# Hand-synchronised pre-LN linear attention and routed MoE kernel: new PSUM bank layout, matmul group ends, input semaphores and constant setup

A Trainium2 kernel in raw Bass, reviewed for correctness before it was run.

## The reference

~~~python
import numpy as np
import jax
import jax.numpy as jnp
def _softmax(x, axis=-1):
    return jax.nn.softmax(x, axis=axis)
def _gelu(x):
    return jax.nn.gelu(x, approximate=True)
def _silu(x):
    return jax.nn.silu(x)
def _sigmoid(x):
    return jax.nn.sigmoid(x)
def _layernorm(x, axis=-1, eps=1e-05):
    m = jnp.mean(x, axis=axis, keepdims=True)
    v = jnp.var(x, axis=axis, keepdims=True)
    return (x - m) / jnp.sqrt(v + eps)
def _scatter_add(tgt, idx, src, axis=0):
    return tgt.at[idx].add(src)
def _segment_sum(src, seg, n):
    return jax.ops.segment_sum(src, seg, n)
kernel_name = 'mk_seq_preln_d1_jaxref_r8_4b14d4'
def setup_inputs(seed: int=0):
    np.random.seed(seed)
    _w = jnp.asarray
    def _L0_attn_setup():
        import jax, jax.numpy as jnp
        import numpy as np
        HEADS = 16
        def _fm(t):
            return jax.nn.elu(t) + 1.0
        key = jax.random.key(seed)
        ks = jax.random.split(key, 9)
        B, N, D = (4, 1024, 128)
        s = 1.0 / np.sqrt(D)
        return {'x': jax.random.normal(ks[0], (B, N, D), dtype=jnp.float32), 'wq': jax.random.normal(ks[1], (D, D), dtype=jnp.float32) * s, 'bq': jnp.zeros((D,), dtype=jnp.float32), 'wk': jax.random.normal(ks[2], (D, D), dtype=jnp.float32) * s, 'bk': jnp.zeros((D,), dtype=jnp.float32), 'wv': jax.random.normal(ks[3], (D, D), dtype=jnp.float32) * s, 'bv': jnp.zeros((D,), dtype=jnp.float32), 'wo': jax.random.normal(ks[4], (D, D), dtype=jnp.float32) * s, 'bo': jnp.zeros((D,), dtype=jnp.float32)}
    _L0_attn_in = _L0_attn_setup()
    def _L0_ffn_setup():
        import jax, jax.numpy as jnp
        import numpy as np
        B, S, D, E, F = (2, 256, 128, 8, 512)
        key = jax.random.key(seed)
        ks = jax.random.split(key, 4)
        return {'hidden_states': jax.random.normal(ks[0], (B, S, D), dtype=jnp.float32), 'Wr': jax.random.normal(ks[1], (D, E), dtype=jnp.float32) * (1.0 / np.sqrt(D)), 'W1': jax.random.normal(ks[2], (E, D, F), dtype=jnp.float32) * (1.0 / np.sqrt(D)), 'b1': jnp.zeros((E, F), dtype=jnp.float32), 'W2': jax.random.normal(ks[3], (E, F, D), dtype=jnp.float32) * (1.0 / np.sqrt(F)), 'b2': jnp.zeros((E, D), dtype=jnp.float32)}
    _L0_ffn_in = _L0_ffn_setup()
    _d = {'L0_attn_x': _L0_attn_in['x'], 'L0_attn_wq': _L0_attn_in['wq'], 'L0_attn_bq': _L0_attn_in['bq'], 'L0_attn_wk': _L0_attn_in['wk'], 'L0_attn_bk': _L0_attn_in['bk'], 'L0_attn_wv': _L0_attn_in['wv'], 'L0_attn_bv': _L0_attn_in['bv'], 'L0_attn_wo': _L0_attn_in['wo'], 'L0_attn_bo': _L0_attn_in['bo'], 'L0_ffn_Wr': _L0_ffn_in['Wr'], 'L0_ffn_W1': _L0_ffn_in['W1'], 'L0_ffn_b1': _L0_ffn_in['b1'], 'L0_ffn_W2': _L0_ffn_in['W2'], 'L0_ffn_b2': _L0_ffn_in['b2']}
    _x0 = _d['L0_attn_x']
    _d['L0_attn_x'] = jax.random.normal(jax.random.fold_in(jax.random.key(seed), 1), (4, 512, 128), dtype=_x0.dtype)
    del _x0
    return _d
def reference(L0_attn_x, L0_attn_wq, L0_attn_bq, L0_attn_wk, L0_attn_bk, L0_attn_wv, L0_attn_bv, L0_attn_wo, L0_attn_bo, L0_ffn_Wr, L0_ffn_W1, L0_ffn_b1, L0_ffn_W2, L0_ffn_b2):
    def _L0_attn_ref(x, wq, bq, wk, bk, wv, bv, wo, bo):
        import jax, jax.numpy as jnp
        import numpy as np
        HEADS = 16
        def _fm(t):
            return jax.nn.elu(t) + 1.0
        B, N, D = x.shape
        H = HEADS
        Dh = D // H
        q = _fm((x @ wq + bq).reshape(B, N, H, Dh))
        k = _fm((x @ wk + bk).reshape(B, N, H, Dh))
        v = (x @ wv + bv).reshape(B, N, H, Dh)
        kv = jnp.einsum('bnhd,bnhe->bhde', k, v)
        z = 1.0 / (jnp.einsum('bnhd,bhd->bnh', q, k.sum(axis=1)) + 1e-06)
        scores = jnp.einsum('bnhd,bhde,bnh->bnhe', q, kv, z)
        out = scores.reshape(B, N, D) @ wo + bo
        return out
    def _L0_ffn_ref(hidden_states, Wr, W1, b1, W2, b2):
        import jax, jax.numpy as jnp
        import numpy as np
        B, S, D, E, F = (2, 256, 128, 8, 512)
        b, s, d = hidden_states.shape
        e = Wr.shape[1]
        x = hidden_states.reshape(b * s, d)
        router_logits = x @ Wr
        router_probs = jax.nn.softmax(router_logits, axis=-1)
        expert_idx = jnp.argmax(router_probs, axis=-1)
        p_max = jnp.max(router_probs, axis=-1, keepdims=True)
        def expert_mlp(w1, bb1, w2, bb2):
            h = jax.nn.gelu(x @ w1 + bb1, approximate=False)
            return h @ w2 + bb2
        outs = jax.vmap(expert_mlp)(W1, b1, W2, b2)
        onehot = jax.nn.one_hot(expert_idx, e, dtype=x.dtype)
        next_states = jnp.einsum('te,etd->td', onehot, outs)
        out = p_max * next_states
        return out.reshape(b, s, d)
    x = L0_attn_x
    x = x + _L0_attn_ref(_layernorm(x, axis=-1), L0_attn_wq, L0_attn_bq, L0_attn_wk, L0_attn_bk, L0_attn_wv, L0_attn_bv, L0_attn_wo, L0_attn_bo)
    x = x + _L0_ffn_ref(_layernorm(x, axis=-1), L0_ffn_Wr, L0_ffn_W1, L0_ffn_b1, L0_ffn_W2, L0_ffn_b2)
    return x
_drawn_inputs = setup_inputs
def setup_inputs(seed=0):
    import zlib
    import numpy as np
    out = dict(_drawn_inputs(seed))
    spreads = {'L0_attn_bq': (0.0, 2.0),
     'L0_attn_bk': (0.0, 2.0),
     'L0_attn_bv': (0.0, 0.1),
     'L0_attn_bo': (0.0, 0.1),
     'L0_ffn_b1': (0.0, 0.314),
     'L0_ffn_b2': (0.0, 0.1)}
    factors = {}
    for name, (base, spread) in spreads.items():
        noise = np.random.default_rng([zlib.crc32(name.encode()), seed]).standard_normal(out[name].shape)
        drawn = base * np.exp(spread * noise) if base else spread * noise
        out[name] = jnp.asarray(drawn.astype(out[name].dtype))
    for name, factor in factors.items():
        out[name] = (out[name] * factor).astype(out[name].dtype)
    return out
~~~

## The kernel before

This version failed with a data race:

~~~text
RaceCondition: Serialization hazard (Pool instruction with Q7 core 0 writing SBUF partitions 32-47 then Pool instruction with Q7 core 2 writing SBUF partitions 32-47): the earlier instruction is Pool instruction #12 and engine Pool is only synchronized with Pool instructions through #8 when the current instruction issues; two Q7 cores both reading, or both writing, the same 16 SBUF partitions at the same time can corrupt data and hang the Pool engine (seen on trn2 hardware). Make the Pool engine wait for the earlier instruction's completion before it issues the current one.
Earlier instruction:
I-245 :  PL Memset out=[dt.float32@part_step_set+65:[[2, 2], [1, 1]]] mode=Const constant=0  update:S[step_s]++1
Current instruction:
I-250 :  PL Memset out=[dt.float32@minus_half_set:[[4, 128], [1, 4]]] mode=Const constant=3204448256  update:S[half_s]++1
~~~

Parts that the change does not touch are left out, as marked.

~~~python
from contextlib import ExitStack
import concourse.bass as bass
from concourse import mybir
F32 = mybir.dt.float32
F16 = mybir.dt.float16
BF16 = mybir.dt.bfloat16
I32 = mybir.dt.int32
U32 = mybir.dt.uint32
ALU = mybir.AluOpType
ACT = mybir.ActivationFunctionType
AX_X = mybir.AxisListType.X
P = 128
HEADS = 16
LN_EPS = 1e-5
DEN_EPS = 1e-6
WARM_START = 14
WARM_ROUTING = 42
WARM_LAST = (2, 6, 4, 24)
def preln_linear_attention_moe(nc, x, wcat, bias, W1, b1, W2, b2, out):
    B, N, D = x.shape
    E, _, F = W1.shape
    assert D == P and N % P == 0 and F % P == 0
    J = N // P
    T = B * J
    TOK = B * N
    HD = D // HEADS
    FC = F // P
    SLOT_TILES = T + E - 1
    RING = 4
    W1_RING = 3
    H_RING = 4
    SHIFT = 7
    MEAN, SCALE, PROB, NUMBER = D, D + 1, D + 2, D + 3
    ROW = D + 4
    REGION = TOK + P
    DE = D + E
    ND = D + HEADS
    VW = E + ND
    CNT = J * E
    SKIP = 2 * TOK
    WQ, WK, WR, WV, WO, WOR, BO = 0, D, 2 * D, 2 * D + E, 3 * D + E, 4 * D + E, 4 * D + 2 * E
    QUAD = 32
    BANK = 512
    assert P == 1 << SHIFT
    with ExitStack() as ctx:
        def sb(name, shape, dt=F32):
            return ctx.enter_context(nc.sbuf_tensor(name, shape, dt))
        def sem(name):
            return ctx.enter_context(nc.semaphore(name))
        rows_dram = nc.dram_tensor("routed_rows", [(E + 1) * REGION, ROW], F32, kind="Internal").ap()
# ... lines 51 to 60 left out
        bias_rows = sb("bias_rows", [P, D + 2 * E], BF16)
        part_step = sb("part_step", [P, 2])
        sel = sb("sel", [P, 4, P], BF16)
        ident = sb("ident", [P, P])
# ... lines 65 to 67 left out
        bo_logits = sb("bo_logits", [P, E])
        head_mask = sb("head_mask", [P, ND])
        before = sb("before", [P, P], F16)
        ones16 = sb("ones16", [P, P], F16)
# ... lines 72 to 85 left out
        xn = sb("xn", [P, T, D])
        xnT = sb("xnT", [P, T, D])
        e_q = sb("e_q", [P, 2, N])
        qT = sb("qT", [P, B, N])
        e_k = sb("e_k", [P, 2 * J, D])
        k_sb = sb("k_sb", [P, T, D])
        v_sb = sb("v_sb", [P, T, VW])
        kvd = sb("kvd", [P, B, ND])
        den = sb("den", [P, T, HEADS])
        zed = sb("zed", [P, T, HEADS])
        sc = sb("sc", [P, T, D])
        scT = sb("scT", [P, T, D])
        x_lg = sb("x_lg", [P, T, E])
        st2 = sb("st2", [P, T, 6])
# ... lines 100 to 129 left out
        hb = sb("hb", [P, H_RING, D])
        tT = sb("tT", [P, RING, P])
        w1_st = sb("w1_st", [P, W1_RING, F])
        hid = sb("hid", [P, 2, FC, P])
        yb = sb("yb", [P, 2, D])
        psum = ctx.enter_context(nc.psum_tensor("psum", [P, 8 * BANK], F32))
        def bank(i, start=0, size=BANK):
            return psum[:, i * BANK + start:i * BANK + start + size]
        xnT_ps = bank(0)
        q_ps = bank(1)
        k_ps = bank(2)
        v_ps = bank(4, -3 * DE, 4 * DE).rearrange("p (j c) -> p j c", c=DE)
        ks_ps = bank(4, 256, ND)
        rk_ps = bank(4, 400, J * E)
        cnt_ps = bank(4, 400 + CNT, E)
        nd_ps = bank(6, -3 * ND, 4 * ND).rearrange("p (j c) -> p j c", c=ND)
        scT_ps = bank(7)
        att_ps = bank(7, -DE, 4 * DE).rearrange("p (j c) -> p j c", c=DE)
        wr_ps = bank(0, 0, E)
        woT_ps = bank(1, 0, P)
        wor_ps = bank(2, 0, E)
        bo_ps = bank(2, E, E)
        warm_ps = bank(5)
        warm2_ps = bank(3)
        tT_ps = [bank(0), bank(1)]
        hid_ps = [bank(2), bank(3)]
        y_ps = [bank(5), bank(6)]
        x_in = [sem(f"x_in{b}") for b in range(B)]
        w_in, bias_in_s = sem("w_in"), sem("bias_in_s")
        b1_in, b2_in, w1_in, w2_in = sem("b1_in"), sem("b2_in"), sem("w1_in"), sem("w2_in")
        pool_set, ident_s, half_s, sel_s, step_s = sem("pool_set"), sem("ident_s"), sem("half_s"), sem("sel_s"), sem("step_s")
        hmask_s, before_s, region_s, tables_s = sem("hmask_s"), sem("before_s"), sem("region_s"), sem("tables_s")
        ones_bf_s, ones16_s, dve_const = sem("ones_bf_s"), sem("ones16_s"), sem("dve_const")
        centre_s, bo_cols_s, wr_mm, woT_mm, wr_s, woT_s, wor_mm, wor_s, bo_s = (
            sem("centre_s"), sem("bo_cols_s"), sem("wr_mm"), sem("woT_mm"), sem("wr_s"), sem("woT_s"), sem("wor_mm"),
            sem("wor_s"), sem("bo_s"))
        bias_ch, bias_done = sem("bias_ch"), sem("bias_done")
        st1_s, mv1_s, ve1_s, rs1_s, nmr1_s, sd1_s = (sem("st1_s"), sem("mv1_s"), sem("ve1_s"), sem("rs1_s"), sem("nmr1_s"),
                                                     sem("sd1_s"))
        xn_s, xnv_s = sem("xn_s"), sem("xnv_s")
        xnT_mm, xnT_s = sem("xnT_mm"), sem("xnT_s")
        q_mm, eq_s, q_s = sem("q_mm"), sem("eq_s"), sem("q_s")
        k_mm, ek_s, k_s, v_mm, v_s = sem("k_mm"), sem("ek_s"), sem("k_s"), sem("v_mm"), sem("v_s")
        ks_mm, kvd_s = sem("ks_mm"), sem("kvd_s")
        nd_mm, den_s, zed_s, sc_s = sem("nd_mm"), sem("den_s"), sem("zed_s"), sem("sc_s")
        scT_mm, scT_s = sem("scT_mm"), sem("scT_s")
        xlg_ch, xlg_s = sem("xlg_ch"), sem("xlg_s")
        att_mm, x1_s, lg_s = sem("att_mm"), sem("x1_s"), sem("lg_s")
        st2_s, mv2_s, ve2_s, rs2_s = sem("st2_s"), sem("mv2_s"), sem("ve2_s"), sem("rs2_s")
        lmax_s, lm_s, pick_s, first_s, onehot_s, total_s = (sem("lmax_s"), sem("lm_s"), sem("pick_s"), sem("first_s"),
                                                            sem("onehot_s"), sem("total_s"))
        lms_s, ex_s, exsum_s, prob_s = sem("lms_s"), sem("ex_s"), sem("exsum_s"), sem("prob_s")
        rk_mm, rkm_s, rank_s, slot_at_s, number_s = sem("rk_mm"), sem("rkm_s"), sem("rank_s"), sem("slot_at_s"), sem("number_s")
        rows_out, pads_out = sem("rows_out"), sem("pads_out")
        cnt_mm, route_ch, tile_expert_s, tile_start_s = (sem("cnt_mm"), sem("route_ch"), sem("tile_expert_s"),
# ... lines 185 to 189 left out
        block = ctx.enter_context(nc.Block())
        x_v = x.rearrange("b (p j) d -> b p j d", j=J)
        out_flat = out.rearrange("b n d -> (b n) d")
        xs = slice(0, D)
        def tiles(b):
            return slice(b * J, (b + 1) * J)
        def tile_values(engine, table, top):
            return nc.values_load_multi_w_load_instructions(
                table[0:1, 0:SLOT_TILES], engines=[engine], min_val=0, max_val=top,
                skip_runtime_bounds_check_because="sums of counts of tokens and tiles, which the shapes bound")[1]
        @block.sync
        def _(sp):
            for h in range(2):
                hs = slice(h * J // 2, (h + 1) * J // 2)
                sp.dma_start(x_sb[:, hs, :], x_v[0][:, hs, :]).then_inc(x_in[0], 16)
            for b in range(1, B):
                sp.dma_start(x_sb[:, tiles(b), :], x_v[b]).then_inc(x_in[b], 16)
            sp.dma_start(b1_sb[:], b1).then_inc(b1_in, 16)
            for h in range(2):
                es = slice(h * E // 2, (h + 1) * E // 2)
                sp.dma_start(w1_sb[:, es, :], W1[es].rearrange("e d f -> d e f")).then_inc(w1_in, 16)
            for c in range(FC):
                sp.dma_start(w2_sb[c][:], W2[:, c * P:(c + 1) * P, :].rearrange("e p d -> p e d")).then_inc(w2_in, 16)
            sp.dma_start(b2_sb[:], b2.rearrange("e d -> (e d)").partition_broadcast(P)).then_inc(b2_in, 16)
            sp.wait_ge(number_s, 2)
            sp.dma_start(rows_dram.rearrange("(r n) c -> r n c", n=REGION)[0:E, REGION - P:, :].rearrange("r p c -> p r c"),
                         pad_rows[:].unsqueeze(1).broadcast_to([P, E, ROW])).then_inc(pads_out, 16)
            sp.wait_ge(tile_start_s, 1)
            at = tile_values(mybir.EngineType.SP, tile_start, (E + 1) * REGION - P)
            sp.wait_ge(pads_out, 16)
            sp.wait_ge(rows_out, 16 * T)
            for i in range(SLOT_TILES):
                sp.dma_start(slot[:, i, :], rows_dram[bass.ds(at[i], P), :]).then_inc(slot_in[i], 16)
            sp.wait_ge(y_out, 16 * SLOT_TILES)
        @block.gpsimd
        def _(pool):
            n = [0]
            def cleared(ins):
                n[0] += 1
                ins.then_inc(pool_set, 1)
                pool.wait_ge(pool_set, n[0])
            def select(t, pattern, cm, op, fill, base=0):
                return pool.affine_select(out=t, in_=t, compare_op=op, fill=fill, base=base, pattern=pattern,
                                          channel_multiplier=cm)
            cleared(pool.memset(ident[:], 0.0))
            select(ident[:], [[-1, P]], 1, ALU.not_equal, 1.0).then_inc(ident_s, 1)
            cleared(pool.memset(part_step[:], -1.0))
            for w in range(4):
                pool.memset(part_step[w * QUAD:w * QUAD + 1, 0:1], 0.0).then_inc(step_s, 1)
                pool.memset(part_step[w * QUAD:w * QUAD + 2, 1:2], 0.0).then_inc(step_s, 1)
            pool.memset(minus_half[:], -0.5).then_inc(half_s, 1)
            pool.wait_ge(ident_s, 1)
            pool.tensor_scalar(centre[:], ident[:], -1.0 / D, None, ALU.add).then_inc(centre_s, 1)
            def ln1(b):
                pool.wait_ge(mv1_s, J * (b + 1))
                pool.tensor_scalar(ve1[:, tiles(b)], mv1[:, tiles(b), 1], LN_EPS, None, ALU.add).then_inc(ve1_s, 1)
                pool.tensor_scalar(nm1[:, tiles(b)], mv1[:, tiles(b), 0], -1.0, None, ALU.mult).then_inc(ve1_s, 1)
                if b == 0:
                    pool.wait_ge(half_s, 1)
                pool.wait_ge(ve1_s, 2 * (b + 1))
                pool.tensor_tensor(rs1[:, tiles(b)], ve1[:, tiles(b)], minus_half[:], ALU.pow).then_inc(rs1_s, 1)
                pool.wait_ge(rs1_s, b + 1)
# ... lines 252 to 261 left out
            def ln2(b):
                if b < B - 1:
                    pool.wait_ge(mv2_s, J * (b + 1))
                    pool.tensor_scalar(ve2[:, tiles(b)], rows[:, tiles(b), SCALE], LN_EPS, None, ALU.add)\
                        .then_inc(ve2_s, 1)
                pool.wait_ge(ve2_s, b + 1)
                pool.tensor_tensor(rows[:, tiles(b), SCALE], ve2[:, tiles(b)], minus_half[:], ALU.pow).then_inc(rs2_s, 1)
            def scatter_rows(b, js):
                pool.wait_ge(slot_at_s, b + 1)
                pool.wait_ge(prob_s, b + 1)
                for j in js:
                    t = b * J + j
                    pool.indirect_dma_start(
                        out=rows_dram, out_offset=bass.IndirectOffsetOnAxis(ap=slot_at[:, t:t + 1].bitcast(U32), axis=0),
                        in_=rows[:, t, :], in_offset=None, bounds_check=(E + 1) * REGION - 1, oob_is_err=False)\
                        .then_inc(rows_out, 16)
            def scatter_output(i):
                pool.wait_ge(y_s, i + 1)
                pool.indirect_dma_start(
                    out=out_flat,
                    out_offset=bass.IndirectOffsetOnAxis(ap=slot[:, i, NUMBER:NUMBER + 1].bitcast(U32), axis=0),
                    in_=slot[:, i, xs], in_offset=None, bounds_check=TOK - 1, oob_is_err=False)\
                    .then_inc(y_out, 16)
            ln1(0)
            cleared(pool.memset(head_mask[:], 1.0))
            hm = head_mask[:, 0:D].rearrange("p (h e) -> p h e", e=HD)
            hs = head_mask[:, D:ND]
            cleared(select(hm, [[-HD, HEADS], [0, HD]], 1, ALU.is_ge, 0.0))
            cleared(select(hs, [[-HD, HEADS]], 1, ALU.is_ge, 0.0))
            ln1(1)
            select(hm, [[HD, HEADS], [0, HD]], -1, ALU.is_ge, 0.0, base=HD - 1).then_inc(hmask_s, 1)
            select(hs, [[HD, HEADS]], -1, ALU.is_ge, 0.0, base=HD - 1).then_inc(hmask_s, 1)
            ln1(2)
            ln1(3)
            pool.tensor_tensor(sd1[:], ve1[:], rs1[:], ALU.mult).then_inc(sd1_s, 1)
            pool.wait_ge(sd1_s, 1)
            cleared(pool.memset(before[:], 1.0))
            select(before[:], [[1, P]], -1, ALU.is_gt, 0.0).then_inc(before_s, 1)
            pool.iota(region[:], pattern=[[0, J], [-1, E]], base=E, channel_multiplier=0,
                      allow_small_or_imprecise_dtypes=True).then_inc(region_s, 1)
            x_logits(0)
            pool.wait_ge(dve_const, 3)
# ... lines 304 to 307 left out
            pool.iota(tile_row0[:], pattern=[[P, SLOT_TILES]], base=E * REGION, channel_multiplier=0,
                      allow_small_or_imprecise_dtypes=True).then_inc(tables_s, 1)
            pool.iota(part_no[:], pattern=[[0, 1]], base=0, channel_multiplier=1,
                      allow_small_or_imprecise_dtypes=True).then_inc(tables_s, 1)
            pool.iota(tile_no[:], pattern=[[1, SLOT_TILES], [0, E - 1]], base=0, channel_multiplier=0,
                      allow_small_or_imprecise_dtypes=True).then_inc(tables_s, 1)
            pool.wait_ge(number_s, 1)
            x_logits(1)
# ... lines 316 to 326 left out
            for i in range(SLOT_TILES):
                scatter_output(i)
        @block.scalar
        def _(act):
            act.dma_start(bias_in[:], bias).then_inc(bias_in_s, 16)
            act.dma_start(w_sb[:], wcat).then_inc(w_in, 16)
            act.preload_act_table(ACT.Exp)
            act.wait_ge(wr_mm, 1)
            act.copy(w_sb[:, WR:WR + E], wr_ps).then_inc(wr_s, 1)
            act.wait_ge(woT_mm, 1)
            act.copy(woT[:], woT_ps).then_inc(woT_s, 1)
            def normalise(b, js):
                act.wait_ge(x_in[b], 32 if b == 0 else 16)
                act.wait_ge(nmr1_s, b + 1)
                for t in [b * J + j for j in js]:
                    act.activation(xn[:, t, :], x_sb[:, t, :], ACT.Identity, bias=nmr1[:, t:t + 1],
                                   scale=rs1[:, t:t + 1]).then_inc(xn_s, 1)
            def copy_xnT(b):
                act.wait_ge(xnT_mm, b + 1)
                act.copy(xnT[:, tiles(b), :], xnT_ps.rearrange("p (j d) -> p j d", j=J)).then_inc(xnT_s, 1)
            def exp_q(b):
                act.wait_ge(q_mm, b + 1)
                act.activation(e_q[:, b % 2, :], q_ps, ACT.Exp, bias=-1.0).then_inc(eq_s, 1)
            def exp_k(b):
                act.wait_ge(k_mm, b + 1)
                act.activation(e_k[:, b % 2 * J:(b % 2 + 1) * J, :], k_ps.rearrange("p (j d) -> p j d", j=J),
                               ACT.Exp, bias=-1.0).then_inc(ek_s, 1)
            def copy_v(b):
                act.wait_ge(v_mm, b + 1)
                act.copy(v_sb[:, tiles(b), 0:DE], v_ps).then_inc(v_s, 1)
            def copy_scT(b):
                act.wait_ge(scT_mm, b + 1)
                act.copy(scT[:, tiles(b), :], scT_ps.rearrange("p (j d) -> p j d", j=J)).then_inc(scT_s, 1)
            def exp_logits(b):
                act.wait_ge(lms_s, b + 1)
                act.activation(ex[:, tiles(b), :], lms[:, tiles(b), :], ACT.Exp).then_inc(ex_s, 1)
            normalise(0, range(J // 2, J))
            act.wait_ge(wor_mm, 1)
            act.copy(w_sb[:, WOR:WOR + E], wor_ps).then_inc(wor_s, 1)
            act.copy(bo_logits[:], bo_ps).then_inc(bo_s, 1)
            copy_xnT(0)
# ... lines 368 to 400 left out
            for i in range(SLOT_TILES):
                if i + 2 < SLOT_TILES:
                    copy_tT(i + 2)
                if i + 1 < SLOT_TILES:
                    gelu(i + 1)
        @block.vector
        def _(dve):
            dve.memset(ones_bf[:], 1.0).then_inc(ones_bf_s, 1)
            dve.memset(sel[:], 0.0).then_inc(sel_s, 1)
            dve.wait_ge(sel_s, 1)
            for w in range(4):
                dve.memset(sel[w * QUAD:(w + 1) * QUAD, w, :], 1.0).then_inc(sel_s, 1)
            def moments1(b):
                for t in range(b * J, (b + 1) * J):
                    if b == 0 and t % 2 == 0:
                        dve.wait_ge(x_in[0], 16 * (t // 2 + 1))
                    elif t % J == 0:
                        dve.wait_ge(x_in[b], 16)
                    dve.bn_stats(st1[:, t, :], x_sb[:, t, :]).then_inc(st1_s, 1)
                for t in range(b * J, (b + 1) * J):
                    dve.wait_ge(st1_s, t + 1)
                    dve.bn_aggr(mv1[:, t, :], st1[:, t, :]).then_inc(mv1_s, 1)
            def bias_parts():
                c = [0]
                def step(ins):
                    c[0] += 1
                    ins.then_inc(bias_ch, 1)
                    dve.wait_ge(bias_ch, c[0])
                dve.wait_ge(bias_in_s, 16)
                step(dve.tensor_scalar(bias_in[0:2 * QUAD, E:E + D], bias_in[0:2 * QUAD, E:E + D], 1.0, None, ALU.add))
                step(dve.tensor_copy(bias_hi[:], bias_in[:]))
                dve.wait_ge(step_s, 8)
                step(dve.scalar_tensor_tensor(out=bias_rest[:], in0=bias_hi[:], scalar=part_step[:, 0:1],
                                              in1=bias_in[:], op0=ALU.mult, op1=ALU.add))
                step(dve.tensor_copy(bias_mid[:], bias_rest[:]))
                dve.scalar_tensor_tensor(out=bias_rows[:], in0=bias_mid[:], scalar=part_step[:, 1:2],
                                         in1=bias_rest[:], op0=ALU.mult, op1=ALU.add).then_inc(bias_done, 1)
            def feature_q(b):
                dve.wait_ge(eq_s, b + 1)
                dve.scalar_tensor_tensor(out=qT[:, b, :], in0=e_q[:, b % 2, :], scalar=1.0, in1=q_ps, op0=ALU.min,
                                         op1=ALU.max).then_inc(q_s, 1)
            def feature_k(b):
                dve.wait_ge(ek_s, b + 1)
                dve.scalar_tensor_tensor(out=k_sb[:, tiles(b), :], in0=e_k[:, b % 2 * J:(b % 2 + 1) * J, :], scalar=1.0,
                                         in1=k_ps.rearrange("p (j d) -> p j d", j=J), op0=ALU.min, op1=ALU.max)\
                    .then_inc(k_s, 1)
            def head_blocks(b):
                dve.wait_ge(ks_mm, b + 1)
                if b == 0:
                    dve.wait_ge(hmask_s, 2)
                dve.tensor_tensor(kvd[:, b, :], ks_ps, head_mask[:], ALU.mult).then_inc(kvd_s, 1)
            def attend(b):
                dve.wait_ge(nd_mm, b + 1)
                dve.tensor_scalar(den[:, tiles(b), :], nd_ps[:, :, D:ND], DEN_EPS, None, ALU.add).then_inc(den_s, 1)
                dve.wait_ge(den_s, b + 1)
                dve.reciprocal(zed[:, tiles(b), :], den[:, tiles(b), :]).then_inc(zed_s, 1)
# ... lines 457 to 461 left out
            def residual(b):
                dve.wait_ge(att_mm, b + 1)
                dve.tensor_tensor(rows[:, tiles(b), xs], att_ps[:, :, xs], x_sb[:, tiles(b), :], ALU.add)\
                    .then_inc(x1_s, 1)
                dve.wait_ge(xlg_s, b + 1)
                dve.tensor_tensor(lg[:, tiles(b), :], att_ps[:, :, D:DE], x_lg[:, tiles(b), :], ALU.add)\
                    .then_inc(lg_s, 1)
            def moments2(b):
                dve.wait_ge(x1_s, b + 1)
                for t in range(b * J, (b + 1) * J):
                    dve.bn_stats(st2[:, t, :], rows[:, t, xs]).then_inc(st2_s, 1)
# ... lines 473 to 475 left out
                if b == B - 1:
                    dve.wait_ge(mv2_s, J * (b + 1))
                    dve.tensor_scalar(ve2[:, tiles(b)], rows[:, tiles(b), SCALE], LN_EPS, None, ALU.add)\
                        .then_inc(ve2_s, 1)
            def route(b):
                ts = tiles(b)
                dve.wait_ge(lg_s, b + 1)
                dve.tensor_reduce(lmax[:, ts], lg[:, ts, :], AX_X, ALU.max).then_inc(lmax_s, 1)
                dve.wait_ge(lmax_s, b + 1)
# ... lines 485 to 496 left out
                dve.wait_ge(onehot_s, b + 1)
                with nc.allow_low_precision(reason="counts up to the tiles of a batch"):
                    dve.tensor_reduce(total[:, b, :], onehot[:, ts, :].rearrange("p j e -> p e j"), AX_X, ALU.add)\
                        .then_inc(total_s, 1)
            def scaled_logits(b):
                ts = tiles(b)
# ... lines 503 to 511 left out
            def slots(b):
                ts = tiles(b)
                dve.wait_ge(rk_mm, b + 1)
                dve.tensor_tensor(rk_m[:, ts, :], rk_ps.rearrange("p (j e) -> p j e", j=J),
                                  onehot[:, ts, :], ALU.mult).then_inc(rkm_s, 1)
                dve.wait_ge(rkm_s, b + 1)
                dve.tensor_reduce(rank[:, ts], rk_m[:, ts, :], AX_X, ALU.add).then_inc(rank_s, 1)
                dve.wait_ge(rank_s, b + 1)
# ... lines 520 to 528 left out
            dve.wait_ge(w_in, 16)
            dve.tensor_copy(bo_cols[:], w_sb[:, BO:BO + 1].broadcast_to([P, P])).then_inc(bo_cols_s, 1)
            dve.memset(ones16[:], 1.0).then_inc(ones16_s, 1)
            dve.memset(v_sb[:, :, DE:VW], 1.0).then_inc(dve_const, 1)
            dve.memset(rows[:, :, D:ROW], 0.0).then_inc(dve_const, 1)
            dve.memset(pad_rows[:], 0.0).then_inc(dve_const, 1)
# ... lines 535 to 574 left out
            dve.wait_ge(cnt_mm, 1)
            cnt = cnt_ps
            step(dve.tensor_scalar(count_up[:], cnt, float(P - 1), None, ALU.add))
            step(dve.tensor_scalar(tiles_e[:], count_up[:], SHIFT, None, ALU.logical_shift_right))
            dve.scalar_tensor_tensor(out=step_e[:, 1, :], in0=cnt[:, 1:E], scalar=float(P - 1 - REGION),
                                     in1=count_up[:, 0:E - 1], op0=ALU.add, op1=ALU.subtract).then_inc(route_ch, 1)
# ... lines 581 to 584 left out
            with nc.allow_low_precision(reason="whole numbers up to the number of experts"):
                dve.tensor_reduce(tile_expert[:, 0:SLOT_TILES], past[:], AX_X, ALU.add).then_inc(tile_expert_s, 1)
            dve.tensor_scalar(last_first[:], count_up[:, 0:1], float(E * REGION - P - (P - 1)), None, ALU.add)\
                .then_inc(route_ch, 1)
            c[0] += 1
# ... lines 590 to 598 left out
            step(dve.tensor_scalar(again[:], again[:], part_no[:], 0.0, ALU.add, ALU.is_lt))
            step(dve.tensor_scalar(skip_row[:], again[:], float(SKIP), None, ALU.mult))
            dve.wait_ge(tile_expert_s, 1)
            expert = tile_values(mybir.EngineType.DVE, tile_expert, E - 1)
# ... lines 603 to 629 left out
                if i + W1_RING < SLOT_TILES:
                    stage_w1(i + W1_RING)
                    normal_rows(i + 3)
                output_rows(i)
        @block.tensor
        def _(pe):
            def normalised_T(b):
                if b == 0:
                    pe.wait_ge(ident_s, 1)
                    pe.wait_ge(wr_s, 1)
                else:
                    pe.wait_ge(xnT_s, b)
                for j in range(J):
                    if b:
                        pe.wait_ge(xn_s, J // 2 + (b - 1) * J + j + 1)
                    elif j < J // 2:
                        pe.wait_ge(xnv_s, j + 1)
                    else:
                        pe.wait_ge(xn_s, j + 1 - J // 2)
                    last = pe.transpose(xnT_ps[:, j * P:(j + 1) * P], xn[:, b * J + j, :], ident[:])
                last.then_inc(xnT_mm, 1)
            def product_ks(b):
                pe.wait_ge(k_s, b + 1)
                pe.wait_ge(v_s, b + 1)
                if b == 0:
                    pe.wait_ge(dve_const, 1)
                else:
                    pe.wait_ge(kvd_s, b)
                for j in range(J):
                    t = b * J + j
                    last = pe.matmul(ks_ps, k_sb[:, t, :], v_sb[:, t, E:VW], start=j == 0, stop=j == J - 1)
                last.then_inc(ks_mm, 1)
            def product_q(b):
                if b == 0:
                    pe.wait_ge(bias_done, 1)
                    pe.wait_ge(sel_s, 5)
                    pe.wait_ge(woT_s, 1)
                else:
                    pe.wait_ge(q_s, b)
                pe.matmul(q_ps, bias_rows[:, E:E + D], sel[:, 0:1, :].broadcast_to([P, J, P]), start=True, stop=False)
                pe.wait_ge(xnT_s, b + 1)
                pe.matmul(q_ps, w_sb[:, WQ:WQ + D], xnT[:, tiles(b), :].rearrange("p j d -> p (j d)"),
                          start=False, stop=True).then_inc(q_mm, 1)
            def product_k(b):
                if b == 0:
                    pe.wait_ge(wor_s, 1)
                    pe.wait_ge(bo_s, 1)
                else:
                    pe.wait_ge(k_s, b)
                pe.matmul(k_ps, sel[:, 1, :], bias_rows[:, E:E + D].unsqueeze(1).broadcast_to([P, J, D]),
                          start=True, stop=False)
                for j in range(J):
                    last = pe.matmul(k_ps[:, j * D:(j + 1) * D], xnT[:, b * J + j, :], w_sb[:, WK:WK + D],
                                     start=False, stop=True)
                last.then_inc(k_mm, 1)
            def product_v(b):
                if b >= 1:
                    pe.wait_ge(v_s, b)
                pe.matmul(v_ps[:, 0:J - 1, :], sel[:, 2, :],
                          bias_rows[:, 0:DE].unsqueeze(1).broadcast_to([P, J - 1, DE]), start=True, stop=False)
                pe.matmul(v_ps[:, J - 1, :], sel[:, 2, :], bias_rows[:, 0:DE], start=True, stop=False)
                for j in range(J):
                    last = pe.matmul(v_ps[:, j, :], xnT[:, b * J + j, :], w_sb[:, WR:WR + DE], start=False, stop=True)
                last.then_inc(v_mm, 1)
            def product_nd(b):
                pe.wait_ge(q_s, b + 1)
                pe.wait_ge(kvd_s, b + 1)
                if b >= 1:
                    pe.wait_ge(sc_s, b)
                for j in range(J):
                    last = pe.matmul(nd_ps[:, j, :], qT[:, b, j * P:(j + 1) * P], kvd[:, b, :], start=True, stop=True)
                last.then_inc(nd_mm, 1)
            def scores_T(b):
                pe.wait_ge(sc_s, b + 1)
                if b >= 1:
                    pe.wait_ge(x1_s, b)
                    pe.wait_ge(lg_s, b)
                for j in range(J):
                    last = pe.transpose(scT_ps[:, j * P:(j + 1) * P], sc[:, b * J + j, :], ident[:])
                last.then_inc(scT_mm, 1)
            def product_o(b):
                pe.wait_ge(scT_s, b + 1)
                pe.matmul(att_ps[:, 0, :], sel[:, 3, :], bias_rows[:, E:E + DE], start=True, stop=False)
                pe.matmul(att_ps[:, 1:J, :], sel[:, 3, :],
                          bias_rows[:, E:E + DE].unsqueeze(1).broadcast_to([P, J - 1, DE]), start=True, stop=False)
                for j in range(J):
                    last = pe.matmul(att_ps[:, j, :], scT[:, b * J + j, :], w_sb[:, WO:WO + DE], start=False, stop=True)
                last.then_inc(att_mm, 1)
            def rank_sums(b):
                if b == 0:
                    pe.wait_ge(before_s, 1)
                    pe.wait_ge(ones16_s, 1)
                else:
                    pe.wait_ge(rkm_s, b)
                pe.wait_ge(onehot_s, b + 1)
                pe.wait_ge(total_s, b + 1)
                t0 = b * J
                rk = rk_ps
                pe.matmul(rk, before[:], onehot[:, tiles(b), :].rearrange("p j e -> p (j e)"), start=True, stop=False)
                for a in range(b):
                    pe.matmul(rk.rearrange("p (j e) -> p j e", e=E), ones16[:],
                              total[:, a:a + 1, :].broadcast_to([P, J, E]), start=False, stop=False)
                for j in range(J - 1):
                    last = pe.matmul(rk[:, (j + 1) * E:].rearrange("p (j e) -> p j e", e=E), ones16[:],
                                     onehot[:, t0 + j:t0 + j + 1, :].broadcast_to([P, J - 1 - j, E]), start=False,
                                     stop=j == J - 2)
                last.then_inc(rk_mm, 1)
            def counts():
                for a in range(B):
                    last = pe.matmul(cnt_ps, ones16[:], total[:, a, :], start=a == 0, stop=a == B - 1)
                last.then_inc(cnt_mm, 1)
            def keep_warm(n, dst):
                for _ in range(n):
                    pe.matmul(dst, ones_bf[:, 0:P], ones_bf[:], start=True, stop=True)
            pe.wait_ge(ones_bf_s, 1)
            keep_warm(WARM_START, warm_ps)
            pe.wait_ge(w_in, 16)
            pe.wait_ge(centre_s, 1)
            pe.matmul(wr_ps, centre[:], w_sb[:, WR:WR + E], start=True, stop=True).then_inc(wr_mm, 1)
            pe.transpose(woT_ps, w_sb[:, WO:WO + D], ident[:]).then_inc(woT_mm, 1)
            pe.wait_ge(wr_s, 1)
            pe.wait_ge(woT_s, 1)
            pe.matmul(wor_ps, woT[:], w_sb[:, WR:WR + E], start=True, stop=True)
            pe.wait_ge(bo_cols_s, 1)
            pe.matmul(bo_ps, bo_cols[:], w_sb[:, WR:WR + E], start=True, stop=True).then_inc(wor_mm, 1)
            normalised_T(0)
            product_q(0)
# ... lines 757 to 768 left out
                product_v(s)
                scores_T(s - 1)
            product_o(B - 2)
            product_ks(B - 1)
            keep_warm(WARM_LAST[0], warm2_ps)
            product_nd(B - 1)
            keep_warm(WARM_LAST[1], warm2_ps)
            scores_T(B - 1)
            rank_sums(B - 2)
            keep_warm(WARM_LAST[2], warm2_ps)
            product_o(B - 1)
            keep_warm(WARM_LAST[3], warm2_ps)
            rank_sums(B - 1)
            counts()
            keep_warm(WARM_ROUTING, warm2_ps)
            pe.wait_ge(tile_expert_s, 1)
            expert = tile_values(mybir.EngineType.PE, tile_expert, E - 1)
            def slots_T(i):
                if i >= 2:
                    pe.wait_ge(tT_s, i - 1)
                pe.wait_ge(h_s, i + 1)
                pe.transpose(tT_ps[i % 2][:, 0:P], hb[:, i % H_RING, :], ident[:]).then_inc(tT_mm, 1)
            def hidden(i):
                pe.wait_ge(tT_s, i + 1)
                pe.wait_ge(w1_s, i + 1)
                if i >= 2:
                    pe.wait_ge(hid_s, (i - 1) * FC)
                for c in range(FC):
                    last = pe.matmul(hid_ps[i % 2][:, c * P:(c + 1) * P], w1_st[:, i % W1_RING, c * P:(c + 1) * P],
                                     tT[:, i % RING, :], start=True, stop=True)
                last.then_inc(hid_mm, 1)
            def down(i):
                if i == 0:
# ... lines 802 to 805 left out
                for c in range(FC):
                    last = pe.matmul(y_ps[i % 2][:, 0:D], hid[:, i % 2, c, :],
                                     w2_sb[c][:].rearrange("p e d -> p (e d)")[:, bass.ds(expert[i] * D, D)],
                                     start=c == 0, stop=c == FC - 1)
                last.then_inc(y_mm, 1)
            slots_T(0)
            slots_T(1)
# ... lines 813 to 819 left out
_INS = ['L0_attn_x', 'L0_attn_wq', 'L0_attn_bq', 'L0_attn_wk', 'L0_attn_bk', 'L0_attn_wv', 'L0_attn_bv', 'L0_attn_wo',
        'L0_attn_bo', 'L0_ffn_Wr', 'L0_ffn_W1', 'L0_ffn_b1', 'L0_ffn_W2', 'L0_ffn_b2']
def layout(inputs):
    import numpy as _np
    x, wq, bq, wk, bk, wv, bv, wo, bo, Wr, W1, b1, W2, b2 = [_np.ascontiguousarray(inputs[name]) for name in _INS]
    E, F = b1.shape
    room = _np.zeros((P, E), _np.float32)
    wcat = _np.ascontiguousarray(_np.concatenate([wq, wk, Wr, wv, wo, room, bo[:, None]], axis=1))
    bias = _np.zeros((P, P + 2 * E), _np.float32)
    for i, b in enumerate((bq, bk, bv, bo)):
# ... lines 830 to 832 left out
def kernel(**inputs):
    import concourse.bacc as _bacc
    from concourse import mybir as _mybir
    from concourse.bass_utils import run_bass_kernel_spmd as _run
    nc = _bacc.Bacc("TRN2", target_bir_lowering=False, num_devices=1)
    arrays, args = {}, []
    for name, a in layout(inputs).items():
        arrays[f"in_{name}_dram"] = a
        args.append(nc.dram_tensor(f"in_{name}_dram", a.shape, _mybir.dt.from_np(a.dtype), kind="ExternalInput").ap())
    shape = inputs['L0_attn_x'].shape
    args.append(nc.dram_tensor("out_0_dram", shape, _mybir.dt.float32, kind="ExternalOutput").ap())
# ... lines 844 to 847 left out
~~~

## The change

The change removes hazards from a hand-synchronised Bass kernel without altering its arithmetic. The `part_step` constants are built on VectorE instead of GpSimd, and the two half-loads of batch 0 get a semaphore each. The key-sum, rank and count accumulators leave bank 4 for banks 2 and 0, with waits that keep each bank free until its last reader is done. Group ends (`stop`) now fall on the last matmul of each bank, and the expert counts are issued before the last rank sums.

~~~diff
--- before.py
+++ after.py
@@ -138,11 +138,11 @@
         xnT_ps = bank(0)
         q_ps = bank(1)
         k_ps = bank(2)
         v_ps = bank(4, -3 * DE, 4 * DE).rearrange("p (j c) -> p j c", c=DE)
-        ks_ps = bank(4, 256, ND)
-        rk_ps = bank(4, 400, J * E)
-        cnt_ps = bank(4, 400 + CNT, E)
+        ks_ps = bank(2, 0, ND)
+        rk_ps = bank(0, 0, J * E)
+        cnt_ps = bank(0, CNT, E)
         nd_ps = bank(6, -3 * ND, 4 * ND).rearrange("p (j c) -> p j c", c=ND)
         scT_ps = bank(7)
         att_ps = bank(7, -DE, 4 * DE).rearrange("p (j c) -> p j c", c=DE)
         wr_ps = bank(0, 0, E)
@@ -153,9 +153,10 @@
         warm2_ps = bank(3)
         tT_ps = [bank(0), bank(1)]
         hid_ps = [bank(2), bank(3)]
         y_ps = [bank(5), bank(6)]
-        x_in = [sem(f"x_in{b}") for b in range(B)]
+        x0_in = [sem(f"x0_in{h}") for h in range(2)]
+        x_in = [None] + [sem(f"x_in{b}") for b in range(1, B)]
         w_in, bias_in_s = sem("w_in"), sem("bias_in_s")
         b1_in, b2_in, w1_in, w2_in = sem("b1_in"), sem("b2_in"), sem("w1_in"), sem("w2_in")
         pool_set, ident_s, half_s, sel_s, step_s = sem("pool_set"), sem("ident_s"), sem("half_s"), sem("sel_s"), sem("step_s")
         hmask_s, before_s, region_s, tables_s = sem("hmask_s"), sem("before_s"), sem("region_s"), sem("tables_s")
@@ -200,9 +201,9 @@
         @block.sync
         def _(sp):
             for h in range(2):
                 hs = slice(h * J // 2, (h + 1) * J // 2)
-                sp.dma_start(x_sb[:, hs, :], x_v[0][:, hs, :]).then_inc(x_in[0], 16)
+                sp.dma_start(x_sb[:, hs, :], x_v[0][:, hs, :]).then_inc(x0_in[h], 16)
             for b in range(1, B):
                 sp.dma_start(x_sb[:, tiles(b), :], x_v[b]).then_inc(x_in[b], 16)
             sp.dma_start(b1_sb[:], b1).then_inc(b1_in, 16)
             for h in range(2):
@@ -232,12 +233,8 @@
                 return pool.affine_select(out=t, in_=t, compare_op=op, fill=fill, base=base, pattern=pattern,
                                           channel_multiplier=cm)
             cleared(pool.memset(ident[:], 0.0))
             select(ident[:], [[-1, P]], 1, ALU.not_equal, 1.0).then_inc(ident_s, 1)
-            cleared(pool.memset(part_step[:], -1.0))
-            for w in range(4):
-                pool.memset(part_step[w * QUAD:w * QUAD + 1, 0:1], 0.0).then_inc(step_s, 1)
-                pool.memset(part_step[w * QUAD:w * QUAD + 2, 1:2], 0.0).then_inc(step_s, 1)
             pool.memset(minus_half[:], -0.5).then_inc(half_s, 1)
             pool.wait_ge(ident_s, 1)
             pool.tensor_scalar(centre[:], ident[:], -1.0 / D, None, ALU.add).then_inc(centre_s, 1)
             def ln1(b):
@@ -335,9 +332,9 @@
             act.copy(w_sb[:, WR:WR + E], wr_ps).then_inc(wr_s, 1)
             act.wait_ge(woT_mm, 1)
             act.copy(woT[:], woT_ps).then_inc(woT_s, 1)
             def normalise(b, js):
-                act.wait_ge(x_in[b], 32 if b == 0 else 16)
+                act.wait_ge(x_in[b] if b else x0_in[1], 16)
                 act.wait_ge(nmr1_s, b + 1)
                 for t in [b * J + j for j in js]:
                     act.activation(xn[:, t, :], x_sb[:, t, :], ACT.Identity, bias=nmr1[:, t:t + 1],
                                    scale=rs1[:, t:t + 1]).then_inc(xn_s, 1)
@@ -409,13 +406,18 @@
             dve.memset(sel[:], 0.0).then_inc(sel_s, 1)
             dve.wait_ge(sel_s, 1)
             for w in range(4):
                 dve.memset(sel[w * QUAD:(w + 1) * QUAD, w, :], 1.0).then_inc(sel_s, 1)
+            dve.memset(part_step[:], -1.0).then_inc(step_s, 1)
+            dve.wait_ge(step_s, 1)
+            for w in range(4):
+                dve.memset(part_step[w * QUAD:w * QUAD + 1, 0:1], 0.0).then_inc(step_s, 1)
+                dve.memset(part_step[w * QUAD:w * QUAD + 2, 1:2], 0.0).then_inc(step_s, 1)
             def moments1(b):
                 for t in range(b * J, (b + 1) * J):
                     if b == 0 and t % 2 == 0:
-                        dve.wait_ge(x_in[0], 16 * (t // 2 + 1))
-                    elif t % J == 0:
+                        dve.wait_ge(x0_in[t // 2], 16)
+                    elif b and t % J == 0:
                         dve.wait_ge(x_in[b], 16)
                     dve.bn_stats(st1[:, t, :], x_sb[:, t, :]).then_inc(st1_s, 1)
                 for t in range(b * J, (b + 1) * J):
                     dve.wait_ge(st1_s, t + 1)
@@ -428,9 +430,9 @@
                     dve.wait_ge(bias_ch, c[0])
                 dve.wait_ge(bias_in_s, 16)
                 step(dve.tensor_scalar(bias_in[0:2 * QUAD, E:E + D], bias_in[0:2 * QUAD, E:E + D], 1.0, None, ALU.add))
                 step(dve.tensor_copy(bias_hi[:], bias_in[:]))
-                dve.wait_ge(step_s, 8)
+                dve.wait_ge(step_s, 9)
                 step(dve.scalar_tensor_tensor(out=bias_rest[:], in0=bias_hi[:], scalar=part_step[:, 0:1],
                                               in1=bias_in[:], op0=ALU.mult, op1=ALU.add))
                 step(dve.tensor_copy(bias_mid[:], bias_rest[:]))
                 dve.scalar_tensor_tensor(out=bias_rows[:], in0=bias_mid[:], scalar=part_step[:, 1:2],
@@ -638,8 +640,10 @@
                     pe.wait_ge(ident_s, 1)
                     pe.wait_ge(wr_s, 1)
                 else:
                     pe.wait_ge(xnT_s, b)
+                if b >= 3:
+                    pe.wait_ge(rkm_s, b - 2)
                 for j in range(J):
                     if b:
                         pe.wait_ge(xn_s, J // 2 + (b - 1) * J + j + 1)
                     elif j < J // 2:
@@ -652,10 +656,8 @@
                 pe.wait_ge(k_s, b + 1)
                 pe.wait_ge(v_s, b + 1)
                 if b == 0:
                     pe.wait_ge(dve_const, 1)
-                else:
-                    pe.wait_ge(kvd_s, b)
                 for j in range(J):
                     t = b * J + j
                     last = pe.matmul(ks_ps, k_sb[:, t, :], v_sb[:, t, E:VW], start=j == 0, stop=j == J - 1)
                 last.then_inc(ks_mm, 1)
@@ -674,29 +676,32 @@
                 if b == 0:
                     pe.wait_ge(wor_s, 1)
                     pe.wait_ge(bo_s, 1)
                 else:
-                    pe.wait_ge(k_s, b)
+                    pe.wait_ge(kvd_s, b)
                 pe.matmul(k_ps, sel[:, 1, :], bias_rows[:, E:E + D].unsqueeze(1).broadcast_to([P, J, D]),
                           start=True, stop=False)
                 for j in range(J):
                     last = pe.matmul(k_ps[:, j * D:(j + 1) * D], xnT[:, b * J + j, :], w_sb[:, WK:WK + D],
-                                     start=False, stop=True)
+                                     start=False, stop=j == J - 1)
                 last.then_inc(k_mm, 1)
             def product_v(b):
                 if b >= 1:
                     pe.wait_ge(v_s, b)
                 pe.matmul(v_ps[:, 0:J - 1, :], sel[:, 2, :],
                           bias_rows[:, 0:DE].unsqueeze(1).broadcast_to([P, J - 1, DE]), start=True, stop=False)
                 pe.matmul(v_ps[:, J - 1, :], sel[:, 2, :], bias_rows[:, 0:DE], start=True, stop=False)
                 for j in range(J):
-                    last = pe.matmul(v_ps[:, j, :], xnT[:, b * J + j, :], w_sb[:, WR:WR + DE], start=False, stop=True)
+                    last = pe.matmul(v_ps[:, j, :], xnT[:, b * J + j, :], w_sb[:, WR:WR + DE], start=False,
+                                     stop=j >= J - 2)
                 last.then_inc(v_mm, 1)
             def product_nd(b):
                 pe.wait_ge(q_s, b + 1)
                 pe.wait_ge(kvd_s, b + 1)
                 if b >= 1:
                     pe.wait_ge(sc_s, b)
+                    pe.wait_ge(x1_s, b)
+                    pe.wait_ge(lg_s, b)
                 for j in range(J):
                     last = pe.matmul(nd_ps[:, j, :], qT[:, b, j * P:(j + 1) * P], kvd[:, b, :], start=True, stop=True)
                 last.then_inc(nd_mm, 1)
             def scores_T(b):
@@ -712,9 +717,10 @@
                 pe.matmul(att_ps[:, 0, :], sel[:, 3, :], bias_rows[:, E:E + DE], start=True, stop=False)
                 pe.matmul(att_ps[:, 1:J, :], sel[:, 3, :],
                           bias_rows[:, E:E + DE].unsqueeze(1).broadcast_to([P, J - 1, DE]), start=True, stop=False)
                 for j in range(J):
-                    last = pe.matmul(att_ps[:, j, :], scT[:, b * J + j, :], w_sb[:, WO:WO + DE], start=False, stop=True)
+                    last = pe.matmul(att_ps[:, j, :], scT[:, b * J + j, :], w_sb[:, WO:WO + DE], start=False,
+                                     stop=j in (0, J - 1))
                 last.then_inc(att_mm, 1)
             def rank_sums(b):
                 if b == 0:
                     pe.wait_ge(before_s, 1)
@@ -734,8 +740,10 @@
                                      onehot[:, t0 + j:t0 + j + 1, :].broadcast_to([P, J - 1 - j, E]), start=False,
                                      stop=j == J - 2)
                 last.then_inc(rk_mm, 1)
             def counts():
+                pe.wait_ge(rkm_s, B - 1)
+                pe.wait_ge(total_s, B)
                 for a in range(B):
                     last = pe.matmul(cnt_ps, ones16[:], total[:, a, :], start=a == 0, stop=a == B - 1)
                 last.then_inc(cnt_mm, 1)
             def keep_warm(n, dst):
@@ -777,10 +785,10 @@
             rank_sums(B - 2)
             keep_warm(WARM_LAST[2], warm2_ps)
             product_o(B - 1)
             keep_warm(WARM_LAST[3], warm2_ps)
+            counts()
             rank_sums(B - 1)
-            counts()
             keep_warm(WARM_ROUTING, warm2_ps)
             pe.wait_ge(tile_expert_s, 1)
             expert = tile_values(mybir.EngineType.PE, tile_expert, E - 1)
             def slots_T(i):
~~~

## The check

The check is the build for the chip, then a run in the instruction-level simulator with its race detector on. The run must end, and the outputs must be finite and agree with the reference within bounds. The ways it can end:

A. it passes
B. a data race: two accesses to the same memory (SBUF, PSUM or DRAM) that nothing orders, a PSUM bank conflict among them
C. a semaphore race: a wait that different increments can meet, or an increment or clear that is not ordered with a wait and can change what the wait sees
D. deadlock or hang: instructions wait on each other for ever, whether the build finds the cycle, the simulator stops, or the run times out
E. NaN or inf turns up in an output or on the way
F. wrong values: finite, but they differ from the reference by more than the check allows
G. a read of memory that was never written or still holds another tile's data, or an access out of bounds
H. the build refuses the kernel: no space, an operand or instruction that the hardware rules do not allow, or a check of the builder such as low-precision accumulation
I. the chip stops the program with an error

## The review, before the run

Sizes: B=4, J=4, E=8, D=128, DE=136, ND=144. Lines marked as left out hide parts of the PE loop and most of the DVE schedule, so some orders are inferred.

**Reported hazard.** The Pool memsets that started at partitions 32, 64 and 96 are gone. The Pool instructions still visible start at partition 0, so each Q7 core keeps its own 16 partitions. On DVE, `part_step` is filled, `dve.wait_ge(step_s, 1)` follows, and eight zero memsets bring the count to 9. `dve.wait_ge(step_s, 9)` matches 1+8. Start partitions 0/32/64/96 are legal and the values are unchanged.

**Batch 0 loads.** Two DMAs shared `x_in[0]`, so a wait for 16 could be met by parts of both. Now t=0 waits `x0_in[0]` and t=2 waits `x0_in[1]`. ACT's `normalise(0, range(J // 2, J))` reads only tiles 2 and 3, so `x0_in[1]` suffices. No visible line still uses `x_in[0]`.

**Bank 2 (`wor`/`bo`, `k_ps`, `ks_ps`).**
- `product_k(0)` waits `wor_s` and `bo_s`.
- `product_ks(b)` waits `k_s` b+1. `k_s` follows `ek_s`, so the ACT and DVE reads of `k_ps` are both over.
- `product_k(b)` waits `kvd_s` b, the DVE read of `ks_ps`. The dropped waits are implied if `product_ks(b-1)` precedes `product_k(b)` on PE, which the visible tail supports.

**Bank 0 (`wr`, `xnT_ps`, `rk_ps`, `cnt_ps`, `tT_ps[0]`).**
- The tail holds `rank_sums(2)` and `rank_sums(3)`, so 0 and 1 sit in the loop, most likely as `rank_sums(s-2)`.
- If they follow `product_q(s)`, its wait `xnT_s` s+1 has released ACT's read.
- `normalised_T(3)` waits `rkm_s` 1, the read of `rank_sums(0)`. Later rank sums wait `rkm_s` b.
- `counts()` waits `rkm_s` 3 and `total_s` 4.
- `rank_sums(3)` then writes the bank that holds `cnt_ps`. The columns differ (0–31 against 32–39), and per the Trainium skill's "PSUM — Partial Sum Buffer" a starting matmul clears bits, not data, so the counts survive.
- The DVE read of `cnt_ps` is conflict-free only if `slots(3)`, which waits `rk_mm` 4, comes earlier on DVE. The old PE order, ranks then counts, suggests that it does.

**Bank 6.** `nd_ps` tile 3 uses columns 0–143 and `att_ps` tile 0 uses 376–511. `product_nd(b)` now waits `x1_s` b and `lg_s` b, both DVE reads of the previous `att_ps`. In the other direction, `product_o(b)` follows `scT_s` b+1, hence `sc_s` b+1.

**Other banks.**
- Bank 7: `scores_T` waits `x1_s` and `lg_s`; `product_o` waits `scT_s`.
- Banks 3 and 4: `product_v` waits `v_s`. `warm2_ps` is written only after `product_ks(3)` has waited `v_s` 4.
- Bank 1: `product_q` waits `q_s`.
- Bank 5: only PE writes `warm_ps`, and `nd_ps` is guarded by `sc_s`.
- Expert phase: the visible waits on `tT_s` and `hid_s` cover reuse of `tT_ps` and `hid_ps`, and `tile_expert_s` comes after the attention reads.

**Group ends.** `k_ps` fills one bank and stops at j=3. `v_ps` stops at j=2 (bank 3) and j=3 (bank 4). `att_ps` stops at j=0 (bank 6) and j=3 (bank 7). Each open group ends once, and no other group interleaves in its bank.

**Deadlock.** Two new edges need the hidden DVE order. `residual(b-1)` must precede `attend(b)`, and `slots(0)` must precede `feature_q(3)`. PE issues `product_o(s-2)` before `product_nd(s-1)`, so DVE most naturally follows suit. `counts()` adds no cycle: `rank_sums(3)` already needed the same two values.

**Numerics and space.** Shapes are unchanged (`VW - E` = 144 = ND). One semaphore is added.

**Least trusted place.** Bank 0, shared by ACT's `xnT_ps` read and DVE's rank and count reads. Its safety rests on the hidden order, with the `residual`/`attend` order next.

Chances: A 0.61, B 0.16, C 0.04, D 0.10, E 0.01, F 0.03, G 0.02, H 0.02, I 0.01.

Forecast: A.

## The result

The version passed the check. It also gave the right result on a Trainium2 chip.

## Why

**The reported hazard is gone by construction.** The printed race names `part_step_set+65:[[2, 2], [1, 1]]`. `part_step` has two columns, so element 65 is partition 32, column 1. That is the w=1 trip of the second Pool memset in the old loop. The message has Q7 core 0 writing partitions 32-47 there, and core 2 writing the same partitions in the `minus_half` memset, with no wait between. The change deletes these Pool memsets and fills `part_step` on VectorE. `dve.wait_ge(step_s, 1)` orders the fill before the eight zero writes, and `dve.wait_ge(step_s, 9)` counts 1+8 before the read. Had that wait stayed at 8, it would by itself have proved only the fill and seven of the zero writes (not run).

**Bank 2, now shared by `k_ps` and `ks_ps`.** `product_ks(b)` waits `pe.wait_ge(k_s, b + 1)`. The DVE instruction behind `k_s` itself waits `ek_s`, so both reads of `k_ps` are over. `product_k(b)` waits `pe.wait_ge(kvd_s, b)`, which is DVE's read of `ks_ps`. Both dropped waits are implied. `kvd_s` at b needs `ks_mm` at b, from `product_ks(b-1)`, which had waited `k_s` at b. `k_s` at b+1 needs `product_k(b)`, which had waited `kvd_s` at b. Had `product_k` kept only `k_s`, its own waits would not have stopped PE from overwriting `ks_ps` while `head_blocks` read it (not run; the PE loop that might have held another wait is left out).

**Bank 6, shared by tile 3 of `nd_ps` and tile 0 of `att_ps`.** The columns are 0-143 and 376-511, but the bank is the same. `product_nd(b)` now waits `x1_s` and `lg_s` at b, the two DVE reads of the previous `att_ps`. The same waits close the other direction. `x1_s` at b needs `product_o(b-1)`, so that write is finished before `product_nd(b)` can put new sums in the bank for DVE to read. `product_o(b)` itself follows `scT_s`, hence `sc_s`, for its own batch. The visible tail agrees: `product_o(B - 2)` stands before `product_nd(B - 1)`.

**Bank 0, shared by `xnT_ps`, `rk_ps` and `cnt_ps`.** `normalised_T(3)` waits `rkm_s` at 1, and each later `rank_sums(b)` waits `rkm_s` at b. `counts()` waits `rkm_s` at 3 and now runs before `rank_sums(3)`. The starting matmul of `rank_sums(3)` clears only written-bits, so the finished counts in columns 32-39 keep their data. In the old order, `counts()` with this wait could have written the bank while DVE read the ranks of batch 3 (not run).

**Progress.** In PE order, `rank_sums(2)` and `product_o(3)` both stand before `counts()`. They feed `rkm_s` at 3 and `total_s` at 4. `rank_sums(3)` already needed those values, so the swap adds no cycle.

**Inputs.** Each half of batch 0 has its own semaphore. A wait for 16 can no longer be met by pieces of two transfers.

**Numbers.** The moved accumulators keep shapes and operands. Apart from those destinations and the place of `counts()`, only `stop` flags changed in the matmuls, and the Trainium skill's "PSUM — Partial Sum Buffer" says the last-matmul flag has no observable effect on hardware.

**Not settled.** The earlier run shows one race only. No run shows whether the bank moves, the split semaphore, the `stop` changes or the new waits were needed. The rest of the PE loop and the DVE schedule are left out. That DVE reads the ranks of batch 3 before the counts, that `residual(b-1)` precedes `attend(b)`, and that no rank sum meets ACT's read of `xnT_ps` in bank 0, are inferred from the pass rather than read from printed lines.

## On a chip

A simulator pass leaves open whether anything it failed to order stays apart under real timing, since the PSUM skill page says the chip does not arbitrate two engines in one bank and quadrant: it raises an error while the run goes on to its end, and reads near the edge of an overlap can be wrong with no error. The chip run reported here gave the right result, which answers this for that run's timing and no more.

## The review in hindsight

The forecast was right. What decided it was following each shared bank from the last reader to the next writer, as in "`product_k(b)` waits `kvd_s` b, the DVE read of `ks_ps`", and checking the `counts()` swap against both written-bits and columns.

Two steps were looser than the code allowed. "The dropped waits are implied if `product_ks(b-1)` precedes `product_k(b)` on PE" carries a needless condition for safety. `kvd_s` at b cannot arrive until `product_ks(b-1)` has run, so the opposite order would hang rather than race.

For bank 6, "`product_o(b)` follows `scT_s` b+1, hence `sc_s` b+1" covers DVE's reads of `nd_ps` up to the same batch. On that step alone, the next batch's `nd_ps` could also be under read. The new `x1_s` wait in `product_nd` closes that, because it forces `product_o` of the earlier batch to finish first. The review came close when it noted the PE order under deadlock.

Its doubt about the hidden DVE order was fair, since those lines are left out.

## What to carry to other kernels

When accumulators move to another PSUM bank, list every reader and writer of the whole bank, not of the columns, and give each write a wait that leads back to the last read on another engine. Check each read, too, against the other engines' writes and reads of that bank, since two reads can also collide. When a wait is replaced, follow the new semaphore to its producer and check that the old condition is implied. Give each DMA in flight its own semaphore, unless every wait on a shared one takes the total of all its DMAs.
